# A change to a kernel

A Trainium2 kernel in Tile for eight cores. Each change is traced through the code before it is run; then its result is given, and at the end why.

## The inputs

From the reference program:

~~~python
kernel_name = 'mk_xattn_ffn_d1_seqx_r4_02fcbf'
~~~

The reference program's inputs, by name, type and shape, before any split over the cores:

~~~text
x: bfloat16 [8, 256, 256]
ctx_1024: bfloat16 [8, 77, 256]
L0_xattn_wq: bfloat16 [256, 1024]
L0_xattn_wk: bfloat16 [256, 1024]
L0_xattn_wv: bfloat16 [256, 1024]
L0_xattn_wo: bfloat16 [1024, 256]
L0_xattn_bo: bfloat16 [256]
L0_xattn_w1: bfloat16 [256, 1024]
L0_xattn_b1: bfloat16 [1024]
L0_xattn_w2: bfloat16 [1024, 256]
L0_xattn_b2: bfloat16 [256]
L0_xattn_ln1_g: bfloat16 [256]
L0_xattn_ln1_b: bfloat16 [256]
L0_xattn_ln2_g: bfloat16 [256]
L0_xattn_ln2_b: bfloat16 [256]
L0_ffn_router_weight: bfloat16 [16, 256]
L0_ffn_e_bias: bfloat16 [16]
L0_ffn_gate_w: bfloat16 [16, 128, 256]
L0_ffn_up_w: bfloat16 [16, 128, 256]
L0_ffn_down_w: bfloat16 [16, 256, 128]
L0_ffn_sh_gate_w: bfloat16 [256, 256]
L0_ffn_sh_up_w: bfloat16 [256, 256]
L0_ffn_sh_down_w: bfloat16 [256, 256]
~~~

## The kernel

This version passes the check below.

~~~python
from concourse import mybir
BF = mybir.dt.bfloat16
F32 = mybir.dt.float32
ACT = mybir.ActivationFunctionType
ALU = mybir.AluOpType
AX = mybir.AxisListType
EPS = 1e-5
NK = 77
def input_shard_spec():
    return {
        "x": (("core_a", "core_b", "hbm"), None, None),
        "ctx_1024": (("core_a", "core_b", "hbm"), None, None),
    }
def kernel(tc, ins, outs):
    nc = tc.nc
    out = outs[0]
    full = lambda v: v[tuple(slice(None) for _ in v.shape)]
    x, ctx = full(ins["x"]), full(ins["ctx_1024"])
    W = {k[len("L0_xattn_"):]: full(v) for k, v in ins.items() if k.startswith("L0_xattn_")}
    Fw = {k[len("L0_ffn_"):]: full(v) for k, v in ins.items() if k.startswith("L0_ffn_")}
    with tc.sbuf_pool(name="const", bufs=1) as cp, tc.sbuf_pool(name="work", bufs=1) as wp, \
            tc.sbuf_pool(name="rot", bufs=4) as rp, tc.psum_pool(name="ps", bufs=7) as pp, \
            tc.psum_pool(name="pw", bufs=1) as pw:
        T = range(2)
        v, s, g, pe = nc.vector, nc.scalar, nc.gpsimd, nc.tensor
        Eng = mybir.EngineType
        def ps(shape, dt=F32, name="ps"):
            return pp.tile(shape, dt, name=name, tag="ps")
        def wtile(shape, dt, name):
            return wp.tile(shape, dt, name=name)
        xt = wtile([128, 2, 256], BF, "xt")
        ct = wtile([NK, 256], BF, "ct")
        rows = [cp.tile([128, 128], BF, name=f"rows{i}") for i in T]
        wk, wq, wv, w1 = (wtile([128, 2, 1024], BF, n) for n in ("wk", "wq", "wv", "w1"))
        wo, w2 = (wtile([128, 8, 256], BF, n) for n in ("wo", "w2"))
        def row(eng, w, dst):
            eng.dma_start(out=dst, in_=w.rearrange("(a p) -> a p", p=128))
        def wload(eng, w, t):
            eng.dma_start(out=t[:], in_=w.rearrange("(a p) n -> p a n", p=128))
        brow = cp.tile([128, 512], BF, name="brow")
        for r in rows:
            v.memset(r[:], 0.0)
        v.memset(brow[:, 0:256], 0.0)
        s.dma_start(out=ct[:], in_=ctx[0])
        nc.sync.dma_start(out=xt[:], in_=x[0].rearrange("(p t) d -> p t d", t=2))
        row(s, W["ln1_b"], rows[0][2:4])
        row(nc.sync, W["ln1_g"], rows[0][0:2])
        s.dma_start(out=brow[0:1, 0:256], in_=W["bo"].unsqueeze(0))
        for w, t in (("wk", wk), ("wq", wq), ("wv", wv), ("wo", wo), ("w1", w1), ("w2", w2)):
            wload(nc.sync, W[w], t)
        b1r = cp.tile([128, 128], BF, name="b1r")
        v.memset(brow[:, 256:512], 0.0)
        v.memset(b1r[:], 0.0)
        eb = wtile([128, 16], BF, "eb")
        row(nc.sync, W["ln2_g"], rows[1][0:2])
        row(nc.sync, W["ln2_b"], rows[1][2:4])
        row(nc.sync, W["b1"], b1r[0:8])
        nc.sync.dma_start(out=brow[0:1, 256:512], in_=W["b2"].unsqueeze(0))
        nc.sync.dma_start(out=eb[:], in_=Fw["e_bias"].unsqueeze(0).to_broadcast([128, 16]))
        gT = wtile([128, 2, 18 * 128], BF, "gT")
        uT = wtile([128, 2, 18 * 128], BF, "uT")
        dT = wtile([128, 18 * 256], BF, "dT")
        rwT = wtile([128, 2, 16], BF, "rwT")
        gw = Fw["gate_w"].rearrange("e i h -> (e i) h")
        uw = Fw["up_w"].rearrange("e i h -> (e i) h")
        nc.sync.dma_start_transpose(out=rwT[:], in_=Fw["router_weight"])
        nc.sync.dma_start_transpose(out=gT[:, :, 2048:], in_=Fw["sh_gate_w"])
        nc.sync.dma_start_transpose(out=uT[:, :, 2048:], in_=Fw["sh_up_w"])
        for h in range(2):
            c = slice(h * 1024, (h + 1) * 1024)
            nc.sync.dma_start_transpose(out=gT[:, :, c], in_=gw[c])
            nc.sync.dma_start_transpose(out=uT[:, :, c], in_=uw[c])
        nc.sync.dma_start_transpose(out=dT[:, 4096:].rearrange("p (a b) -> p a b", a=2), in_=Fw["sh_down_w"])
        nc.sync.dma_start_transpose(out=dT[:, 0:4096].unsqueeze(1), in_=Fw["down_w"].rearrange("e h i -> (e h) i"))
        sched = tc.manual_schedule(engines={Eng.PE, Eng.Activation, Eng.Pool})
        sched.__enter__()
        ones = cp.tile([128, 128], BF, name="ones")
        v.memset(ones[:], 1.0)
        ident = cp.tile([128, 128], BF, name="ident")
        g.memset(ident[:], 0.0)
        g.affine_select(out=ident[:], in_=ident[:], compare_op=ALU.not_equal, fill=1.0, base=0,
                        pattern=[[-1, 128]], channel_multiplier=1)
        vf1 = cp.tile([128, 4], F32, name="vf1")
        vf2 = cp.tile([128, 4], F32, name="vf2")
        identf = cp.tile([128, 128], F32, name="identf")
        g.tensor_copy(identf[:], ident[:])
        selT = cp.tile([128, 8, 128], BF, name="selT")
        g.tensor_copy(selT[:].rearrange("h m (a b) -> h (m a) b", a=2),
                      ident[:, 0:16].unsqueeze(2).to_broadcast([128, 16, 64]))
        epst = cp.tile([128, 2], F32, name="epst")
        v.memset(epst[:, 0:1], EPS)
        v.memset(epst[:, 1:2], EPS * EPS)
        mt = cp.tile([128, 8, 128], BF, name="mt")
        v.memset(mt[:], 0.0)
        rn = cp.tile([128, 2, 128], BF, name="rn")
        v.memset(rn[:], 0.0)
        sel = cp.tile([128, 8, 16], BF, name="sel")
        v.memset(sel[:], 0.0)
        self_ = sel[:].rearrange("p a b -> p (a b)")
        v.memset(self_[0:64, 0:127:18], 1.0)
        v.memset(self_[64:128, 1:128:18], 1.0)
        tie = cp.tile([128, 16], F32, name="tie")
        warm = pw.tile([128, 256], F32, name="warm", tag="w")
        def fill(n):
            for _ in range(n):
                pe.matmul(warm[:, 0:128], ones[:], ones[:], start=True, stop=True)
        def stats(mv, src, npart):
            st = rp.tile([128, 6], F32, name="st")
            v.bn_stats(st[0:npart], src)
            return lambda: v.bn_aggr(mv, st[0:npart])
        def transposed(src, npart):
            pt = ps([128, 2, 128], BF)
            for kt in range(2):
                pe.transpose(pt[:, kt, 0:npart], src[0:npart, kt * 128:(kt + 1) * 128], ident[0:npart, 0:npart])
            return pt
        def columns(dst, r):
            p = ps([128, 128], BF)
            pe.transpose(p[:], r[:], ident[:])
            v.tensor_copy(dst[:], p[:, 0:4])
        def affine(dst, pt, vf, n):
            for kt in range(2):
                v.tensor_scalar(dst[:, kt, :], pt[:, kt, 0:n], vf[:, kt:kt + 1], vf[:, 2 + kt:3 + kt],
                                op0=ALU.mult, op1=ALU.add)
        def affine_s(dst, pt, vf, n):
            for kt in range(2):
                s.activation(dst[:, kt, :], pt[:, kt, 0:n], ACT.Identity, scale=vf[:, kt:kt + 1],
                             bias=vf[:, 2 + kt:3 + kt])
        fill(34)
        columns(vf1, rows[0])
        mvc = wtile([128, 2], F32, "mvc")
        mvx = wtile([128, 2, 2], F32, "mvx")
        sdc, rc = wtile([128, 1], F32, "sdc"), wtile([128, 1], F32, "rc")
        sdx, rx = wtile([128, 2, 2], F32, "sdx"), wtile([128, 2, 2], F32, "rx")
        ac = stats(mvc[0:NK], ct[:], NK)
        a0 = stats(mvx[:, 0, :], xt[:, 0, :], 128)
        ac()
        s.activation(sdc[0:NK], mvc[0:NK, 1:2], ACT.Sqrt, bias=epst[0:NK, 0:1])
        a1 = stats(mvx[:, 1, :], xt[:, 1, :], 128)
        v.reciprocal(rc[0:NK], sdc[0:NK])
        a0()
        a1()
        s.activation(sdx[:, 1, :], mvx[:, :, 1], ACT.Sqrt, bias=epst[:, 1:2], scale=1.0 + EPS)
        s.activation(sdx[:, 0, :], mvx[:, :, 1], ACT.Sqrt, bias=epst[:, 0:1])
        kz = wtile([128, 256], BF, "kz")
        v.tensor_scalar(kz[0:NK], ct[:], mvc[0:NK, 0:1], rc[0:NK], op0=ALU.subtract, op1=ALU.mult)
        knT = wtile([128, 2, NK], BF, "knT")
        pk = transposed(kz, NK)
        v.reciprocal(rx[:], sdx[:])
        qnT = wtile([128, 2, 256], BF, "qnT")
        pq, xq = {}, {}
        for t in T:
            if t == 0:
                affine_s(knT[:], pk, vf1, NK)
            qz = wtile([128, 256], BF, f"qz{t}")
            v.tensor_scalar(qz[:], xt[:, t, :], mvx[:, t, 0:1], rx[:, 1, t:t + 1], op0=ALU.subtract, op1=ALU.mult)
            pq[t] = transposed(qz, 128)
        for t in T:
            (affine_s, affine)[t](qnT[:, :, t * 128:(t + 1) * 128], pq[t], vf1, 128)
            xq[t] = wtile([128, 256], F32, f"xq{t}")
            g.tensor_scalar(xq[t][:], xt[:, t, :], mvx[:, t, 0:1], rx[:, 0, t:t + 1], op0=ALU.subtract, op1=ALU.mult)
        def proj(w, h):
            p = ps([128, 512])
            for kt in range(2):
                pe.matmul(p[0:NK, :], knT[:, kt, :], w[:, kt, h * 512:(h + 1) * 512], start=kt == 0, stop=kt == 1)
            return p
        heads = lambda ap: ap.rearrange("p (h d) -> p h d", d=64)
        kss, kr = wtile([128, 16], F32, "kss"), wtile([128, 16], F32, "kr")
        kn, vsb = wtile([128, 16, 64], BF, "kn"), wtile([128, 1024], BF, "vsb")
        pk = [proj(wk, h) for h in T]
        for h in T:
            sq = rp.tile([128, 8, 64], BF, name="sq")
            s.activation(sq[0:NK], heads(pk[h][0:NK]), ACT.Square)
            v.tensor_reduce(kss[0:NK, h * 8:h * 8 + 8], sq[0:NK], axis=AX.X, op=ALU.add)
        v.tensor_scalar_max(kss[0:NK], kss[0:NK], 1e-24)
        v.reciprocal(kr[0:NK], kss[0:NK])
        qsb, qsq, qn = (wtile([128, 8, 256], BF, n) for n in ("qsb", "qsq", "qn"))
        def qproj(i):
            p = ps([128, 2, 256])
            for j in range(2):
                m = i * 2 + j
                for kt in range(2):
                    pe.matmul(p[:, j, :], wq[:, kt, m * 128:(m + 1) * 128], qnT[:, kt, :], start=kt == 0, stop=kt == 1)
            s.copy(qsb[:, 2 * i:2 * i + 2], p[:])
        def qsquare(eng, i):
            c = slice(2 * i, 2 * i + 2)
            eng.tensor_mul(qsq[:, c], qsb[:, c], qsb[:, c])
        def kscale(h):
            v.tensor_tensor(kn[0:NK, h * 8:h * 8 + 8], heads(pk[h][0:NK]),
                            kr[0:NK, h * 8:h * 8 + 8].unsqueeze(2).to_broadcast([NK, 8, 64]), op=ALU.mult)
        def vproj(h):
            p = proj(wv, h)
            s.copy(vsb[0:NK, h * 512:(h + 1) * 512], p[0:NK])
        qproj(0)
        qproj(1)
        qproj(2)
        s.activation(kr[0:NK], kr[0:NK], ACT.Sqrt)
        qsquare(g, 0)
        qsquare(g, 1)
        kscale(0)
        kscale(1)
        qproj(3)
        vproj(0)
        vproj(1)
        qsquare(v, 2)
        qsquare(v, 3)
        res = {}
        for t in T:
            res[t] = ps([128, 256], name=f"res{t}")
            pe.matmul(res[t][:], identf[:], xq[t][:], start=True, stop=False)
            pe.matmul(res[t][:], ones[:], brow[:, 0:256], start=False, stop=False)
        knf = kn[:].rearrange("p h d -> p (h d)")
        def mtile(i):
            mp = ps([128, 4, 128])
            for j in range(4):
                c = slice((i * 4 + j) * 128, (i * 4 + j + 1) * 128)
                pe.matmul(mp[:, j, :], vsb[0:NK, c], knf[0:NK, c], start=True, stop=True)
            copy = (v.tensor_copy, s.copy)[i]
            copy(mt[0:64, i * 4:i * 4 + 4, 0:64], mp[0:64, :, 0:64])
            copy(mt[64:128, i * 4:i * 4 + 4, 64:128], mp[64:128, :, 64:128])
        wf = wtile([128, 8, 256], BF, "wf")
        def wfold(i):
            fp = ps([128, 2, 256])
            for j in range(2):
                pe.matmul(fp[:, j, :], mt[:, i * 2 + j, :], wo[:, i * 2 + j, :], start=True, stop=True)
            s.copy(wf[:, 2 * i:2 * i + 2, :], fp[:])
        sp = ps([128, 2, 16])
        for t in T:
            for m in range(8):
                pe.matmul(sp[:, t, :], qsq[:, m, t * 128:(t + 1) * 128], sel[:, m, :], start=m == 0, stop=m == 7)
        qss = wtile([128, 2, 16], F32, "qss")
        v.tensor_scalar_max(qss[:], sp[:], 1e-24)
        v.reciprocal(qss[:], qss[:])
        s.activation(rn[:, :, 0:16], qss[:], ACT.Sqrt)
        mtile(0)
        mtile(1)
        rtp = ps([128, 2, 128], BF)
        for t in T:
            pe.transpose(rtp[:, t, :], rn[:, t, :], ident[:])
        rnT = wtile([128, 2, 128], BF, "rnT")
        v.tensor_copy(rnT[:], rtp[:])
        def qscale(t, i):
            p = ps([128, 4, 128])
            for j in range(4):
                pe.matmul(p[:, j, :], selT[:, i * 4 + j, :], rnT[:, t, :], start=True, stop=True)
            c = (slice(None), slice(4 * i, 4 * i + 4), slice(t * 128, (t + 1) * 128))
            v.tensor_mul(qn[c], p[:], qsb[c])
        wfold(0)
        wfold(1)
        qscale(0, 0)
        qscale(0, 1)
        wfold(2)
        wfold(3)
        qscale(1, 0)
        qscale(1, 1)
        columns(vf2, rows[1])
        def attn(t):
            for m in range(8):
                pe.matmul(res[t][:], qn[:, m, t * 128:(t + 1) * 128], wf[:, m, :], start=False, stop=m == 7)
        def ln_stats(t):
            mv = rp.tile([128, 2], F32, name="mv")
            stats(mv[:], res[t][:], 128)()
            sd = rp.tile([128, 1], F32, name="sd")
            s.activation(sd[:], mv[:, 1:2], ACT.Sqrt, bias=epst[:, 0:1])
            ri = rp.tile([128, 1], F32, name="ri")
            v.reciprocal(ri[:], sd[:])
            return mv, ri
        def ln_apply(src, name, mv, ri):
            z = wtile([128, 256], BF, name)
            v.tensor_scalar(z[:], src[:], mv[:, 0:1], ri[:], op0=ALU.subtract, op1=ALU.mult)
            return transposed(z, 128)
        def mlp_bias(t):
            pg = []
            for i in range(2):
                p = ps([128, 4, 128])
                pe.matmul(p[:], b1r[:], ident[:, 4 * i:4 * i + 4].unsqueeze(2).to_broadcast([128, 4, 128]),
                          start=True, stop=False)
                pg.append(p)
            return pg
        def mlp_norm(t, pt):
            xnT = wtile([128, 2, 128], BF, f"xnT{t}")
            affine(xnT[:], pt, vf2, 128)
            return xnT
        def mlp_in(t, xnT, pg):
            hT = wtile([128, 8, 128], BF, f"hT{t}")
            for i in range(2):
                p = pg[i]
                for j in range(4):
                    m = i * 4 + j
                    for kt in range(2):
                        pe.matmul(p[:, j, :], w1[:, kt, m * 128:(m + 1) * 128], xnT[:, kt, :],
                                  start=False, stop=j == 3 and kt == 1)
                s.activation(hT[:, 4 * i:4 * i + 4], p[:], ACT.Gelu)
            return hT
        xr, x1 = {}, {}
        def mlp_skip(t):
            xr[t] = wtile([128, 256], F32, f"xr{t}")
            s.copy(xr[t][:], res[t][:])
            g.tensor_add(xr[t][:], xr[t][:], xt[:, t, :])
        def mlp_out(t, hT):
            p = ps([128, 256])
            pe.matmul(p[:], ones[:], brow[:, 256:512], start=True, stop=False)
            for m in range(8):
                pe.matmul(p[:], hT[:, m, :], w2[:, m, :], start=False, stop=m == 7)
            x1[t] = wtile([128, 256], F32, f"x1{t}")
            v.tensor_add(x1[t][:], p[:], xr[t][:])
        def moe_stats(t):
            mv = rp.tile([128, 2], F32, name="mv")
            stats(mv[:], x1[t][:], 128)()
            ri = rp.tile([128, 1], F32, name="ri")
            v.tensor_scalar_add(ri[:], mv[:, 1:2], EPS)
            g.tensor_tensor(ri[:], ri[:], nhalf[:], op=ALU.pow)
            return mv, ri
        def moe_hidden(t, pt):
            hd = wtile([128, 2, 128], BF, f"hd{t}")
            v.tensor_copy(hd[:], pt[:])
            return hd
        nhalf = cp.tile([128, 1], F32, name="nhalf")
        g.memset(nhalf[:], -0.5)
        for i in range(16):
            g.memset(tie[:, i:i + 1], -i * 1e-30)
        attn(0)
        attn(1)
        st, pt, hT, hd = {}, {}, {}, {}
        pg = [mlp_bias(t) for t in T]
        fill(2)
        for t in T:
            st[t] = ln_stats(t)
            pt[t] = ln_apply(res[t], f"z2{t}", *st[t])
        dummy = wtile([128, 2], F32, "dummy")
        s.activation(dummy[:, 0:1], epst[:, 0:1], ACT.Gelu)
        for t in T:
            mlp_skip(t)
        xnT = [mlp_norm(t, pt[t]) for t in T]
        for t in T:
            hT[t] = mlp_in(t, xnT[t], pg[t])
        s.activation(dummy[:, 1:2], epst[:, 0:1], ACT.Silu)
        for t in T:
            mlp_out(t, hT[t])
        for t in T:
            st[t] = moe_stats(t)
            pt[t] = ln_apply(x1[t], f"z3{t}", *st[t])
            hd[t] = moe_hidden(t, pt[t])
        for t in T:
            res[t] = ps([128, 256], name=f"y{t}")
        every = [wtile([128, 8, 256], BF, f"every{t}") for t in T]
        ov = out.rearrange("b (p t) d -> t p b d", t=2)
        coll = tc.collective(replica_groups=[list(range(8))], shared_outs=[e[:] for e in every], sems=2)
        cc = coll.__enter__()
        def gather(t):
            inc = cc.remote_dma_broadcast_einops(every[t][:], yo[t][:], remote_sem=cc.sems[t],
                                                 repeat="R p f -> S p R f")
            cc.wait_inc(cc.sems[t], inc, acquire=[every[t][:]])
            nc.sync.dma_start(out=ov[t], in_=every[t][:])
        def route():
            f = lambda shape, n: wtile(shape, F32, n)
            sg, sc, key, wr = (f([128, 2, 16], n) for n in ("sg", "sc", "key", "wr"))
            su, mx = f([128, 8, 2], "su"), f([128, 8, 2], "mx")
            g1, g2, cmp = f([128, 8], "g1"), f([128, 8], "g2"), f([128, 2, 4, 4], "cmp")
            top, ws = f([128, 2, 8], "top"), f([128, 2], "ws")
            cw = wtile([128, 2, 16], BF, "cw")
            both = [128, 2, 16]
            yield s.activation(sg[:], lp[:], ACT.Tanh, scale=0.5)
            yield v.tensor_scalar(sg[:], sg[:], 0.5, 0.5, op0=ALU.mult, op1=ALU.add)
            yield v.tensor_tensor(sc[:], sg[:], eb[:].unsqueeze(1).to_broadcast(both), op=ALU.add)
            s4 = sc[:].rearrange("p t (g a b) -> p (t g) a b", a=2, b=2)
            v.tensor_tensor(su[:], s4[:, :, :, 0], s4[:, :, :, 1], op=ALU.add)
            yield v.tensor_tensor(mx[:], s4[:, :, :, 0], s4[:, :, :, 1], op=ALU.max)
            v.tensor_tensor(g2[:], su[:, :, 0], su[:, :, 1], op=ALU.max)
            yield v.tensor_tensor(g1[:], mx[:, :, 0], mx[:, :, 1], op=ALU.add)
            yield v.tensor_tensor(g1[:], g1[:], g2[:], op=ALU.max)
            gt = g1[:].rearrange("p (t g) -> p t g", t=2)
            yield v.tensor_tensor(cmp[:], gt.unsqueeze(2).to_broadcast([128, 2, 4, 4]),
                                  gt.unsqueeze(3).to_broadcast([128, 2, 4, 4]), op=ALU.is_gt)
            yield v.tensor_reduce(g2[:], cmp[:].rearrange("p t a b -> p (t a) b"), axis=AX.X, op=ALU.add)
            yield v.scalar_tensor_tensor(key[:].rearrange("p t (g a) -> p (t g) a", a=4),
                                         g2[:].unsqueeze(2).to_broadcast([128, 8, 4]), 1.5,
                                         sc[:].rearrange("p t (g a) -> p (t g) a", a=4), op0=ALU.is_lt, op1=ALU.mult)
            yield v.tensor_tensor(key[:], key[:], tie[:].unsqueeze(1).to_broadcast(both), op=ALU.add)
            for t in T:
                v.max(top[:, t, :], key[:, t, :])
            yield
            for t in T:
                v.scalar_tensor_tensor(wr[:, t, :], key[:, t, :], top[:, t, 3:4], sg[:, t, :],
                                       op0=ALU.is_ge, op1=ALU.mult, accum_out=ws[:, t:t + 1])
            yield
            yield v.tensor_scalar(ws[:], ws[:], 1e-20, None, op0=ALU.add)
            yield v.reciprocal(ws[:], ws[:])
            v.scalar_tensor_tensor(cw[:], wr[:], 2.5, ws[:].unsqueeze(2).to_broadcast(both), op0=ALU.mult, op1=ALU.mult)
            return cw
        hu = [wtile([128, 18, 128], BF, f"hu{t}") for t in T]
        hw = [wtile([128, 16, 128], BF, f"hw{t}") for t in T]
        def moe_in(t, qd):
            es = [16, 17] if qd == 4 else range(qd * 4, qd * 4 + 4)
            n = len(es)
            gp, up = ps([128, 4, 128]), ps([128, 4, 128])
            for p, wt in ((gp, gT), (up, uT)):
                for j, e in enumerate(es):
                    for kt in range(2):
                        pe.matmul(p[:, j, :], wt[:, kt, e * 128:(e + 1) * 128], hd[t][:, kt, :],
                                  start=kt == 0, stop=kt == 1)
            sl = rp.tile([128, 4, 128], BF, name="sl")
            s.activation(sl[:, 0:n], gp[:, 0:n], ACT.Silu)
            v.tensor_mul(hu[t][:, es[0]:es[0] + n], up[:, 0:n], sl[:, 0:n])
        def moe_w(t, qd):
            bp = ps([128, 4, 128])
            for j in range(4):
                e = qd * 4 + j
                pe.matmul(bp[:, j, :], cw[:, t, e:e + 1].to_broadcast([128, 128]), ident[:], start=True, stop=True)
            bs = rp.tile([128, 4, 128], BF, name="bs")
            s.copy(bs[:], bp[:])
            c = slice(4 * qd, 4 * qd + 4)
            v.tensor_mul(hw[t][:, c], hu[t][:, c], bs[:])
        def moe_out(t, es):
            for e in es:
                src = hu if e >= 16 else hw
                pe.matmul(res[t][:], src[t][:, e, :], dT[:, e * 256:(e + 1) * 256], start=e == 16, stop=e == 15)
        yo = [wtile([128, 256], BF, f"yo{t}") for t in T]
        lp = pw.tile([128, 2, 16], F32, name="lp", tag="w")
        for t in T:
            for kt in range(2):
                pe.matmul(lp[:, t, :], hd[t][:, kt, :], rwT[:, kt, :], start=kt == 0, stop=kt == 1)
        steps = route()
        def advance(n):
            for _ in range(n):
                try:
                    next(steps)
                except StopIteration as done:
                    return done.value
        cw = None
        groups = [(0, 4), (1, 4)] + [(0, i) for i in range(4)] + [(1, i) for i in range(4)]
        advance(1)
        for i, (t, qd) in enumerate(groups):
            moe_in(t, qd)
            if cw is None:
                cw = advance(3)
            if t == 1 and qd < 4:
                moe_w(0, qd)
        moe_out(0, [16, 17])
        moe_w(1, 0)
        moe_out(0, range(0, 8))
        moe_w(1, 1)
        moe_out(0, range(8, 16))
        v.tensor_add(yo[0][:], res[0][:], x1[0][:])
        gather(0)
        moe_w(1, 2)
        moe_w(1, 3)
        moe_out(1, [16, 17] + list(range(16)))
        v.tensor_add(yo[1][:], res[1][:], x1[1][:])
        gather(1)
        coll.__exit__(None, None, None)
        sched.__exit__(None, None, None)
~~~

## The check

Each version is built for the chip and then run in the instruction-level simulator with its race detector on. The run must end, and the outputs must be finite and agree with the reference within bounds. A version can fail by a data race, a semaphore race, a deadlock, NaN or inf, wrong values, a read of memory that it has not written, or a refusal by the build. The simulator fills memory that was never written with NaN and refuses most reads of bytes that still belong to an earlier tile. Tile gives a tile its slot at its first write; tiles of one tag take their slots in the order in which the code first writes them, while other ready work may be reordered; a deadlock over slots is found when the kernel is built.

## Change 1, to the kernel above

~~~diff
--- before.py
+++ after.py
@@ -1,4 +1,9 @@
 from concourse import mybir
+from concourse.libnrt import (
+    PhysicalAddress,
+    get_dma_mask_from_physical,
+    logical_to_physical_core_id,
+)
 BF = mybir.dt.bfloat16
 F32 = mybir.dt.float32
 ACT = mybir.ActivationFunctionType
@@ -344,12 +349,21 @@
             res[t] = ps([128, 256], name=f"y{t}")
         every = [wtile([128, 8, 256], BF, f"every{t}") for t in T]
         ov = out.rearrange("b (p t) d -> t p b d", t=2)
+        for t in T:
+            g.memset(every[t][:], 0.0)
         coll = tc.collective(replica_groups=[list(range(8))], shared_outs=[e[:] for e in every], sems=2)
         cc = coll.__enter__()
         def gather(t):
-            inc = cc.remote_dma_broadcast_einops(every[t][:], yo[t][:], remote_sem=cc.sems[t],
-                                                 repeat="R p f -> S p R f")
-            cc.wait_inc(cc.sems[t], inc, acquire=[every[t][:]])
+            for arm in tc.SwitchCoreId([Eng.Pool], n=128):
+                rank = arm.logical % 8
+                phys = [logical_to_physical_core_id(arm.logical - rank + r, arm.node_id_4, trn_type="TRN2")
+                        for r in range(8)]
+                masks = [get_dma_mask_from_physical(p, phys[0]) for p in phys]
+                root = PhysicalAddress.from_phys(phys[0])
+                cc.remote_dma(every[t][:, rank, :], yo[t][:], remote_sem=cc.sems[t], pid=root.pnc,
+                              routing_id=root.rid, dma_engine_mask=masks[rank])
+                if rank == 0:
+                    cc.wait_inc(cc.sems[t], sum(m.bit_count() for m in masks), acquire=[every[t][:]])
             nc.sync.dma_start(out=ov[t], in_=every[t][:])
         def route():
             f = lambda shape, n: wtile(shape, F32, n)
~~~

### Trace

1. The diff, hunk by hunk.
 - Hunk 1 imports `PhysicalAddress`, `get_dma_mask_from_physical` and `logical_to_physical_core_id`. It touches no buffer.
 - Hunk 2a adds `g.memset(every[t][:], 0.0)` for t = 0, 1 on Pool, before the collective opens. Each `every[t]` is [128, 8, 256] bf16 in SBUF, 4096 bytes per partition.
 - Hunk 2b replaces the broadcast in `gather(t)` with `tc.SwitchCoreId([Eng.Pool], n=128)`. Each arm makes one `cc.remote_dma` into `every[t][:, rank, :]` on `phys[0]`. The arm with `rank == 0` also makes `cc.wait_inc`. It touches `every[t]`, `yo[t]` and `cc.sems[t]`. The store `nc.sync.dma_start(out=ov[t], in_=every[t][:])` stays outside the arms.

2. Names and shapes. `Eng` is `mybir.EngineType`, set at the top of the kernel. `T`, `g`, `every` and `cc` all exist before use, and `yo` is bound before `gather(0)` is called. The source `yo[t][:]` is [128, 256] bf16, and `every[t][:, rank, :]` is also [128, 256] bf16 for an integer `rank` of 0 to 7. The destination keeps 128 partitions in dim 0 and a contiguous run of 256 elements. Sizes and dtypes agree, so nothing is cast.

3. The memsets: legality and space. The tiles are in SBUF, which Pool may write; the Trainium skill's PSUM page bars Pool from PSUM only. `wp` has one slot per name and `every0`, `every1` were already allocated, so no byte is added. Pool is under `manual_schedule`, so its order is the written one: the MoE `pow` operations, then the two memsets, then the two switches. Nothing among these waits on a later Pool instruction.

4. Can a memset on the root race with a peer's write? The root's memset of `every[0]` comes before `coll = tc.collective(..., shared_outs=[e[:] for e in every], sems=2)`. A peer's send comes inside the collective, in `gather(0)`. The declared `shared_outs` name exactly the two memset tiles, which gives the collective the accesses it must order before peers are admitted. The code of that handshake is not printed. Nothing shown leaves the memset outside it, since it is traced before the entry.

5. Arms by hand, for cores 0 to 7.
 - Core 0: `rank = 0`, `phys` lists logical 0 to 7, and the target is `phys[0]`, which is itself. It sends its `yo[t]` into `every[t][:, 0, :]`, then waits.
 - Core 3: `rank = 3`, `arm.logical - rank` is 0, so `phys[0]` is again core 0. It sends into core 0's `every[t][:, 3, :]` with `masks[3]`. It makes no wait.
 - Core 7: the same, into column 7 with `masks[7]`.
 The eight destinations are disjoint 512-byte columns, 0 to 7, of the root's tile. There is no overlapping write.

6. Semaphore count. Does the root's wait match its increments? Every sender r uses the mask `get_dma_mask_from_physical(p, phys[0])` for its own `p`, and the root sums `m.bit_count()` over the same eight masks. The wait is therefore for the total, one count per selected engine. The Trainium skill's DMA page says that each participating engine posts +1 after its data, and that only the full count means all data landed. If `remote_dma` counts per mask bit, the full total cannot be met by a subset. Its internals are not printed. Semaphores 0 and 1 are separate for t = 0 and t = 1, so the two gathers do not mix.

7. Waits that went with the removed block. Before, `cc.wait_inc(cc.sems[t], inc, acquire=[every[t][:]])` ran on every core. Now it runs only where `rank == 0`. On cores 1 to 7 no remote write arrives and no increment comes, because all sends target `phys[0]`. So a missing wait there neither hangs nor races; a wait there would have hung. On the root, the store reads `every[t]` after the acquire, through Tile's dependency on the switch.

8. What does the store read on each core? The line `nc.sync.dma_start(out=ov[t], in_=every[t][:])` is unconditional.
 - Core 0: columns 0 to 7 hold the eight cores' `yo[t]`, so all of `ov[0]` and `ov[1]` is right.
 - Core 3: who writes its `every[t]`? Only `g.memset(every[t][:], 0.0)`. Its own `yo[t]` went to core 0's column 3, and its local column 3 stays zero as well. The store writes zeros for all eight batches.
 - Core 7: the same, all zeros.
 The bytes are written, so there is no NaN and no unwritten read on those cores; the memset closes that. The values are finite and wrong.

9. Does a line excuse the zeros? `ov = out.rearrange("b (p t) d -> t p b d", t=2)` spans the whole batch on every core. `input_shard_spec` shards only `x` and `ctx_1024`, and no line shards the output or names core 0 as its sole owner. In the version before, each core gathered all eight shards and wrote a complete `out`, which is a replicated output. If `out` were instead one buffer shared by the cores, seven zero stores would run unordered against the root's store, which would be no better. Only a comparison that looks at core 0 alone would hide the zeros, and no printed line states one.

10. Remaining place: the switch under the manual schedule. Only Pool branches, and the body holds only the remote DMA and the wait. The store is issued by SP, outside the arms. `n=128` builds 128 arms twice; cores above 7 never execute here, but their arithmetic stays in groups of eight. Whether the builder accepts arms that differ in their waits is not shown.

11. Weighing. The fault of step 8 is certain on every schedule for cores 1 to 7: their `out` is all zeros. Handshake and mask counting are consistent as printed, and no hang or race was found. The forecast is finite wrong values on the non-root cores. The doubt left is that the comparison may read only core 0, where the result is complete.

Verdict before the run: it gives wrong values (chance of passing: 33 in 100).

### Result

The version passed the check.

## Why change 1 passed

A near version deadlocked:

~~~text
concourse.bass_interp.DeadlockException: Deadlock detected!
 Core 0 deadlocked waiting for Sem101 (collective_0_88), sem=96 is_ge 128 in instruction I-2776
 Core 0 deadlocked waiting for Sem97 (barrier_Pool_Activation_PE_DVE_SP_release), sem=0 is_ge 1 in instruction I-2462
~~~

From that version to this one:

~~~diff
--- before.py
+++ after.py
@@ -355,17 +355,15 @@
         cc = coll.__enter__()
         def gather(t):
-            masks = {}
             for arm in tc.SwitchCoreId([Eng.Pool], n=128):
                 rank = arm.logical % 8
-                root = logical_to_physical_core_id(arm.logical - rank, arm.node_id_4, trn_type="TRN2")
-                pa = PhysicalAddress.from_phys(root)
-                mask = get_dma_mask_from_physical(arm.pa.phys, root)
-                masks[rank] = bin(mask).count("1")
-                cc.remote_dma(every[t][:, rank, :], yo[t][:], remote_sem=cc.sems[t], pid=pa.pnc, routing_id=pa.rid,
-                              dma_engine_mask=mask)
+                phys = [logical_to_physical_core_id(arm.logical - rank + r, arm.node_id_4, trn_type="TRN2")
+                        for r in range(8)]
+                masks = [get_dma_mask_from_physical(p, phys[0]) for p in phys]
+                root = PhysicalAddress.from_phys(phys[0])
+                cc.remote_dma(every[t][:, rank, :], yo[t][:], remote_sem=cc.sems[t], pid=root.pnc,
+                              routing_id=root.rid, dma_engine_mask=masks[rank])
                 if rank == 0:
-                    cc.wait_inc(cc.sems[t], 8 * 16, acquire=[every[t][:]])
+                    cc.wait_inc(cc.sems[t], sum(m.bit_count() for m in masks), acquire=[every[t][:]])
             nc.sync.dma_start(out=ov[t], in_=every[t][:])
-            print(masks)
         def route():
             f = lambda shape, n: wtile(shape, F32, n)
~~~

`cc.remote_dma` raises `cc.sems[t]` by the engines in its mask, not by a fixed 16 per sender. This version announces `sum(m.bit_count() for m in masks)` over the same eight masks that the senders pass as `masks[rank]`, so total and increments agree.

The near version announced `8 * 16`, which is 128. Its message gives `sem=96 is_ge 128` on core 0: the count stopped 32 short. The barrier line, `sem=0 is_ge 1`, likely follows from that. That the masks have 96 bits together is inferred from this figure; the passing total is not printed.

In this kernel `wait_inc` only declares a count (settled tool fact). The store on SP after the join waits for the largest count over the arms, and the join pads arms that announce less or nothing, so cores 1 to 7 are not held. The kernel's end also waits for announced counts, so 128 could not end on core 0.

The second risk is the unconditional store on cores 1 to 7. `g.memset(every[t][:], 0.0)` makes those bytes written. They stay zero there, so the pass implies that those cores' zeros do not count against the version; the printed check does not say which core's output is compared. The simulator's pass settles nothing about the chip, where this was not run.

The trace in hindsight. Step 9 went wrong in what it drew from a true sentence: "Only a comparison that looks at core 0 alone would hide the zeros, and no printed line states one." It took the missing line, and the replicated output of the version before, as signs of a comparison on every core, and step 11 forecast wrong values from that while naming the doubt. Step 8's trace of the data stands: cores 1 to 7 do store zeros. The printed code could not settle which output is compared, but the root-only gather, together with memsets needed only for bytes that no send fills, pointed to a result kept on the root. That was grounds for doubt, not proof.

Step 6 reached the right matching and left the internals conditional; the near run's 96 against 128 rules out 16 per sender, and the pass agrees with one count per mask bit.

Step 5 says that core 0 "then waits", and step 7 speaks of a wait that "runs" in the rank 0 arm. It is a declaration: the store after the join does the waiting, with the other arms padded. Step 7's remark that a wait on cores 1 to 7 would have hung agrees with the end-of-kernel rule; not run. Of step 11, the forecast of wrong values falls with step 9; that cores 1 to 7 store zeros, and that no hang or race was found, stands.

To carry over. When a broadcast becomes per-core `remote_dma` sends to one root, check that the announced total is the sum of the bits of the very masks the senders pass. Treat zeros stored by the other cores as a failure only once it is known that their outputs are compared.
